# A change to a kernel

A Trainium2 kernel in raw Bass. Each change is traced through the code before it is run; then its result is given, and at the end why.

## The inputs

From the reference program:

~~~python
kernel_name = 'mk_gnn_resnorm_d2_gnn_r8_33d477'
~~~

The reference program's inputs, by name, type and shape:

~~~text
x: float32 [384, 1024]
src: int32 [6528]
dst: int32 [6528]
edge_type_5: int32 [6528]
edge_type_8: int32 [6528]
L0_gnn_edge_type_weights: float32 [4]
L0_gnn_wq: float32 [1024, 1024]
L0_gnn_bq: float32 [1024]
L0_gnn_wk: float32 [1024, 1024]
L0_gnn_bk: float32 [1024]
L0_gnn_wv: float32 [1024, 1024]
L0_gnn_bv: float32 [1024]
L0_gnn_wiq: float32 [1024, 1024]
L0_gnn_biq: float32 [1024]
L0_gnn_wik: float32 [1024, 1024]
L0_gnn_bik: float32 [1024]
L0_gnn_wiv: float32 [1024, 1024]
L0_gnn_biv: float32 [1024]
L0_gnn_wo: float32 [1024, 1024]
L0_gnn_bo: float32 [1024]
L1_gnn_weight: float32 [8, 1024, 1024]
L1_gnn_root: float32 [1024, 1024]
L1_gnn_bias: float32 [1024]
L1_gnn_w_gate: float32 [2048, 1024]
L1_gnn_b_gate: float32 [1024]
~~~

## The kernel

This version passes the check below. Parts that the changes do not touch are left out, as marked.

~~~python
import concourse.bass as bass
from concourse import mybir
from contextlib import ExitStack
F32 = mybir.dt.float32
F32R = mybir.dt.float32r
BF16 = mybir.dt.bfloat16
F16 = mybir.dt.float16
I32 = mybir.dt.int32
ALU = mybir.AluOpType
ACT = mybir.ActivationFunctionType
AX = mybir.AxisListType
P = 128
N = 384
NT = N // P
D = 1024
KT = D // P
H = 16
DH = D // H
E = 6528
EC = E // P
R = 8
EPS = 1e-5
HALF = 512
UNIT = KT * P
RING = 4
# ... lines 26 to 28 left out
U_WO = 6 * KT
U_ROOT = 7 * KT
U_REL = 8 * KT
U_GX = U_REL + R * KT
U_GU = U_GX + KT
UNITS = U_GU + KT
XC = 4
KEY_PIECES = KT - RING
OH = 3
DIGIT_BITS = 3
DIGIT_SLOTS = 4
DIGIT_LIMIT = float(2 ** (DIGIT_BITS * R))
HALVES = ((0, 27), (27, EC))
FIELD = 4096
FIELD_BITS = 12
ABSENT = -1e30
SCORE_SCALE = 1.0 / (DH ** 0.5)
def build(nc, x_nat, x_t, edges, keys_src, keys_dst, type_w, bias_f, bo, bias, b_gate, weights, out):
    ctx = ExitStack()
    with ctx:
# ... lines 49 to 51 left out
        def region(size):
            at = place[0]
            place[0] += (size + 31) // 32 * 32
            return at
        def sb(name, cols, dt, at=None, parts=P):
            size = cols * (2 if dt in (BF16, F16) else 4)
            if at is None:
                at = region(size)
            return nc.alloc_sbuf_tensor_at(name, [parts, cols], dt, offset=at)
        raw = sb("raw", RING * UNIT, F32)
        w_hi = sb("w_hi", RING * UNIT, F32R)
        w_lo = sb("w_lo", RING * UNIT, F32R)
        ACTS = KT * N
        z1 = region(2 * 3 * ACTS * 4)
        z1b = z1 + 3 * ACTS * 4
        z2 = region(4 * ACTS * 4)
# ... lines 68 to 84 left out
        x1h_hi = sb("x1h_hi", ACTS, F32R, z1b)
        x1h_lo = sb("x1h_lo", ACTS, F32R, z1b + ACTS * 4)
# ... lines 87 to 90 left out
        digits = sb("digits", NT * N, I32, z1b + NT * N * 4)
        both_i = sb("both_i", 2 * N, I32, z1b)
        low_i = sb("low_i", N, I32, z1b + 2 * N * 4)
        high_i = sb("high_i", N, I32, z1b + 3 * N * 4)
        key_src = sb("key_src", E, I32, z2)
        key_row = sb("key_row", E, F32, z2)
        key_dst = sb("key_dst", E, I32, z2 + E * 4)
        t2_hi = sb("t2_hi", 2 * ACTS, F32R, z2)
        t2_lo = sb("t2_lo", 2 * ACTS, F32R, z2 + 2 * ACTS * 4)
        a_hi = sb("a_hi", R * NT * N, F32R, z2)
        ut_hi = sb("ut_hi", ACTS, F32R, z2)
        ut_lo = sb("ut_lo", ACTS, F32R, z2 + ACTS * 4)
        result = sb("result", ACTS, F32, z2 + 2 * ACTS * 4)
        mean_hi = sb("mean_hi", 2 * N, F32R, z2 + 3 * ACTS * 4)
        mean_lo = sb("mean_lo", 2 * N, F32R, z2 + 3 * ACTS * 4 + 2 * N * 4)
        x1 = sb("x1", ACTS, F32, z2 + 3 * ACTS * 4)
# ... lines 107 to 113 left out
        src_oh = sb("src_oh", OH * N, BF16, onehots)
# ... lines 115 to 130 left out
        C_SRC, C_DST, C_CODE, C_REL = (i * EC for i in range(4))
        key_col = sb("key_col", EC, F32)
        dup = sb("dup", EC, F32)
# ... lines 134 to 146 left out
        mv = sb("mv", NT * 2, F32)
        rstd = sb("rstd", NT, F32)
# ... lines 149 to 151 left out
        bank = [ctx.enter_context(nc.psum_tensor(f"bank{i}", [P, HALF], F32)) for i in range(8)]
        def sem(name):
            return ctx.enter_context(nc.semaphore(name))
        raw_loaded = [sem(f"raw_loaded{j}") for j in range(RING)]
        hi_split = sem("hi_split")
        lo_split = sem("lo_split")
        unit_done = sem("unit_done")
        x_loaded = [sem(f"x_loaded{c}") for c in range(XC)]
        small_loaded = sem("small_loaded")
        keys_loaded = [sem(f"keys_loaded{c}") for c in range(KEY_PIECES)]
        const_made = sem("const_made")
        x_hi = sem("x_hi")
        x_ready = sem("x_ready")
        f_hi = sem("f_hi")
        f_lo = sem("f_lo")
        rows_cast = sem("rows_cast")
        cols_turned = sem("cols_turned")
        dve = sem("dve")
        oh_ready = sem("oh_ready")
        oh_used = sem("oh_used")
        digits_saved = sem("digits_saved")
        mask_read = sem("mask_read")
        digit_cut = sem("digit_cut")
        digit_taken = sem("digit_taken")
# ... lines 176 to 219 left out
        x1h_hi_made = sem("x1h_hi_made")
        x1h_ready = sem("x1h_ready")
# ... lines 222 to 231 left out
        out_made = sem("out_made")
        stored = sem("stored")
        CODE0 = 4
        def used_after(n):
            half, p = divmod(n, 4)
            return 2 * EC + 4 * sum(b - a for a, b in HALVES[:half]) + (p + 1) * (HALVES[half][1] - HALVES[half][0])
        MASK_GROUPS = (0, 0, 0, 2, 2, 2, 2, 0)
        MASK_BEFORE_K2 = sum(MASK_GROUPS)
        assert (MASK_BEFORE_K2 + KT + 1) * OH == EC
        CNT_BANKS = 4
        def turned(t, half):
            return bank[(4 if t == 2 else 6) + half][:, :].rearrange("p (k n) -> p k n", k=KT // 2)
        def x1t_tile(x1t, t, half):
            return x1t[:, half * (ACTS // 2):(half + 1) * (ACTS // 2)]\
                .rearrange("p (k n) -> p k n", k=KT // 2)[:, :, t * P:(t + 1) * P]
        block = ctx.enter_context(nc.Block())
        @block.sync
        def _(sp):
            for c in range(XC):
                s = slice(c * ACTS // XC, (c + 1) * ACTS // XC)
                sp.dma_start(xt_raw[:, s], x_t[:, s]).then_inc(x_loaded[c], 16)
                if c == 0:
                    sp.dma_start(raw[:, 0:UNIT], weights[0]).then_inc(raw_loaded[0], 16)
            for j in range(1, RING):
                sp.dma_start(raw[:, j * UNIT:(j + 1) * UNIT], weights[j]).then_inc(raw_loaded[j], 16)
            sp.dma_start(bias_col[:, :], bias_f).then_inc(small_loaded, 16)
            sp.dma_start(erow_i[:, :], edges).then_inc(small_loaded, 16)
            sp.dma_start(tw[:, :], type_w.partition_broadcast(P)).then_inc(small_loaded, 16)
            def load(u, j):
                sp.wait_ge(lo_split, u - RING + 1)
                sp.dma_start(raw[:, j * UNIT:(j + 1) * UNIT],
                             weights[bass.ds(u, 1)].rearrange("a p n -> (a p) n")).then_inc(raw_loaded[j], 16)
            for u in range(RING, KT):
                load(u, u % RING)
                for dst, src in ((key_src, keys_src), (key_dst, keys_dst)):
                    piece = slice((u - RING) * E // KEY_PIECES, (u - RING + 1) * E // KEY_PIECES)
                    sp.dma_start(dst[:, piece], src[piece].partition_broadcast(P))\
                      .then_inc(keys_loaded[u - RING], 16)
            with sp.Fori(2, U_WO // RING + 1) as i:
                for j in range(RING):
                    load(i * RING + j, j)
            sp.wait_ge(score_done, H * NT)
            sp.dma_start(x1[:, :], x_nat).then_inc(xres_loaded, 16)
            sp.wait_ge(logit_made, H * NT)
            sp.dma_start(row_bias[:, :], bo.partition_broadcast(P)).then_inc(bo_loaded, 16)
            with sp.Fori(U_WO // RING + 1, U_REL // RING) as i:
                for j in range(RING):
                    load(i * RING + j, j)
            sp.wait_ge(xb_made, 1)
            sp.dma_start(row_bias[:, :], bias.partition_broadcast(P)).then_inc(rb_loaded, 16)
            with sp.Fori(U_REL // RING, UNITS // RING) as i:
                for j in range(RING):
                    load(i * RING + j, j)
            sp.wait_ge(u_made, 2 * NT)
            sp.dma_start(row_bias[:, :], b_gate.partition_broadcast(P)).then_inc(bg_loaded, 16)
            for t in range(NT):
                sp.wait_ge(out_made, t + 1)
                sp.dma_start(out[t], result[:, t * D:(t + 1) * D]).then_inc(stored, 16)
            sp.wait_ge(stored, 16 * NT)
        @block.gpsimd
        def _(pool):
            g = nc.gpsimd
            g.memset(ident[:, :], 0.0).then_inc(const_made, 1)
            g.memset(ones[:, :], 1.0).then_inc(const_made, 1)
            g.memset(nhalf[:, :], -0.5).then_inc(const_made, 1)
            g.iota(iota_i[:, :], pattern=[[1, N]], base=0, channel_multiplier=0).then_inc(const_made, 1)
            g.iota(erow_s[:, 0:P], pattern=[[0, P]], base=CODE0, channel_multiplier=4).then_inc(const_made, 1)
            pool.wait_ge(const_made, 5)
            g.affine_select(out=ident[:, :], in_=ident[:, :], compare_op=ALU.not_equal, fill=1.0, base=0,
                            pattern=[[-1, P]], channel_multiplier=1).then_inc(const_made, 1)
            g.affine_select(out=later[:, :], in_=ones[:, :], compare_op=ALU.is_gt, fill=0.0, base=0,
                            pattern=[[1, P]], channel_multiplier=-1).then_inc(const_made, 1)
            def split_lo(u, j):
                pool.wait_ge(hi_split, u + 1)
                s = slice(j * UNIT, (j + 1) * UNIT)
                g.tensor_tensor(w_lo[:, s], raw[:, s], w_hi[:, s], ALU.subtract).then_inc(lo_split, 1)
            pool.wait_ge(lo_split, 1)
            for j in range(1, RING):
                split_lo(j, j)
            with pool.Fori(1, U_WO // RING + 1) as i:
                for j in range(RING):
                    split_lo(i * RING + j, j)
            for h in range(H):
                b = h % 3
                pool.wait_ge(rsum, h + 1)
                for t in range(NT):
                    s = slice(t * N, (t + 1) * N)
                    r = sm[:, 12 * b + 9 + t:12 * b + 10 + t]
                    g.tensor_scalar(prob[b][:, s], prob[b][:, s], r, 1.0, ALU.mult, ALU.mult).then_inc(prob_ready, 1)
            with pool.Fori(U_WO // RING + 1, U_ROOT // RING) as i:
                for j in range(RING):
                    split_lo(i * RING + j, j)
            for j in range(RING // 2):
                split_lo(U_ROOT + j, j)
            def inv_std(n):
                pool.wait_ge(var_made, n + 1)
                t = n % NT
                g.tensor_tensor(rstd[:, t:t + 1], vare[:, t:t + 1], nhalf[:, t:t + 1],
                                ALU.pow).then_inc(rstd_made, 1)
            for t in range(NT):
                inv_std(t)
            for j in range(RING // 2, RING):
                split_lo(U_ROOT + j, j)
            with pool.Fori(U_ROOT // RING + 1, UNITS // RING) as i:
                for j in range(RING):
                    split_lo(i * RING + j, j)
            for t in range(NT):
                inv_std(NT + t)
        @block.scalar
        def _(act):
            a = nc.scalar
            def split_hi(u, j, i):
                act.wait_ge(raw_loaded[j], 16 * (i + 1))
                s = slice(j * UNIT, (j + 1) * UNIT)
                a.activation(w_hi[:, s], raw[:, s], ACT.Copy).then_inc(hi_split, 1)
            def split_unit(u):
                if u < UNITS:
                    if u >= RING:
                        act.wait_ge(unit_done, u - RING + 1)
                    split_hi(u, u % RING, u // RING)
# ... lines 352 to 363 left out
            def split_next(first_round, j, lead=0):
                act.wait_ge(raw_loaded[j % RING], (first_round + (j - lead) // RING + 2) * 16)
                s = slice(j % RING * UNIT, (j % RING + 1) * UNIT)
                a.activation(w_hi[:, s], raw[:, s], ACT.Copy).then_inc(hi_split, 1)
            with act.Fori(0, 3) as i:
                for j in range(KT):
# ... lines 370 to 383 left out
            for n in range(2 * NT):
                if n // 2 < NT - 1:
                    act.wait_ge(v_summed, n // 2 + 1)
                else:
                    act.wait_ge(unit_done, U_WO)
                a.activation(v2_hi[:, n * HALF:(n + 1) * HALF], bank[n][:, :], ACT.Copy).then_inc(v_hi, 1)
            for u in range(U_WO + RING - 2, U_WO + RING):
                split_unit(u)
            def softmax(h):
                b = h % 3
                act.wait_ge(negmax, h + 1)
                if h >= 3:
                    act.wait_ge(p_turned, NT * (h - 2))
                for t in range(NT):
                    s = slice((h % 2 * NT + t) * N, (h % 2 * NT + t + 1) * N)
                    a.activation(prob[b][:, t * N:(t + 1) * N], logit[:, s], ACT.Exp, scale=SCORE_SCALE,
                                 bias=sm[:, 12 * b + 3 + t:12 * b + 4 + t],
                                 accum_out=sm[:, 12 * b + 6 + t:12 * b + 7 + t]).then_inc(exp_done, 1)
            def take_pt(h):
                b = h % 2
                for m in range(NT):
                    act.wait_ge(p_turned, NT * h + m + 1)
                    if h >= 2 and m == 0:
                        act.wait_ge(pv_done, h - 1)
                    s = slice((b * NT + m) * N, (b * NT + m + 1) * N)
                    a.activation(pt_hi[:, s], bank[4 + m][:, 0:N], ACT.Copy).then_inc(pt_hi_made, 1)
            def take_o(h):
                act.wait_ge(pv_done, h + 1)
                q = slice(DH * (h % 2), DH * (h % 2) + DH)
                s = slice(h // 2 * N, (h // 2 + 1) * N)
                a.activation(o_hi[q, s], bank[7][q, 0:N], ACT.Identity,
                             bias=bias_col[q, 5 * KT + h // 2:5 * KT + h // 2 + 1]).then_inc(o_hi_made, 1)
# ... lines 416 to 433 left out
            def take_x1t(t):
                for half in range(2):
                    act.wait_ge(x1_turned, 2 * t + half + 1)
                    a.activation(x1t_tile(x1t_hi, t, half), turned(t, half), ACT.Copy).then_inc(x1t_hi_made, 1)
# ... lines 438 to 453 left out
                a.activation(rcount[:, r * N:(r + 1) * N], bank[2 + r % CNT_BANKS][:, 0:N],
                             ACT.Copy).then_inc(cnt_taken, 1)
            for t in range(1, NT):
                take_x1t(t)
            for u in range(U_ROOT + RING - 1, U_REL + RING - 1):
                split_unit(u)
                if u == U_ROOT + RING:
                    a.activation(x1h_hi[:, :], x1[:, :], ACT.Copy).then_inc(x1h_hi_made, 1)
            def take_mean(n, k):
                act.wait_ge(mean_scaled, n + 1)
                act.wait_ge(unit_done, n + (U_REL - 1))
                b = k % 2
                a.activation(mean_hi[:, b * N:(b + 1) * N], bank[6 + b][:, 0:N],
                             ACT.Copy).then_inc(mean_hi_made, 1)
# ... lines 468 to 488 left out
        def _(v):
            d = nc.vector
            chained = [0]
            def after(ins):
                chained[0] += 1
                ins.then_inc(dve, 1)
                v.wait_ge(dve, chained[0])
            d.memset(dup_junk[:, :], 0.0).then_inc(f_lo, RING)
            d.memset(sm[:, :], 0.0).then_inc(oh_used, OH)
            d.memset(rstd[:, :], 0.0).then_inc(mean_ready, 1)
            for c in range(XC):
                s = slice(c * ACTS // XC, (c + 1) * ACTS // XC)
                v.wait_ge(x_hi, c + 1)
                d.tensor_tensor(xt_lo[:, s], xt_raw[:, s], xt_hi[:, s], ALU.subtract).then_inc(x_ready, 1)
                if c == 0:
                    v.wait_ge(hi_split, 1)
                    d.tensor_tensor(w_lo[:, 0:UNIT], raw[:, 0:UNIT], w_hi[:, 0:UNIT],
                                    ALU.subtract).then_inc(lo_split, 1)
            v.wait_ge(small_loaded, 48)
            v.wait_ge(const_made, 5)
# ... lines 509 to 518 left out
            v.wait_ge(tw_act, 1)
            d.tensor_scalar(tw2[:, :], tw2[:, :], 1.0, None, ALU.add).then_inc(tw_dve, 1)
            v.wait_ge(tw_act, 2)
            v.wait_ge(tw_dve, 2)
# ... lines 523 to 531 left out
            power8 = w_digit[:, :].bitcast(F32)
            def take_tile(u, j):
                v.wait_ge(f_hi, u + 1)
                d.scalar_tensor_tensor(t1_lo[:, bass.ds(u * N, N)], bank[j % RING][:, 0:N],
                                       bias_col[:, bass.ds(u, 1)], t1_hi[:, bass.ds(u * N, N)],
                                       ALU.add, ALU.subtract).then_inc(f_lo, 1)
            for u in range(KT):
                take_tile(u, u)
                if u >= RING:
                    v.wait_ge(keys_loaded[u - RING], 2 * 16)
                    s = slice((u - RING) * E // KEY_PIECES, (u - RING + 1) * E // KEY_PIECES)
                    after(d.scalar_tensor_tensor(key_row[:, s], key_src[:, s], float(N), key_dst[:, s],
                                                 ALU.mult, ALU.add))
            def find_later(c):
                d.scalar_tensor_tensor(dup_junk[:, :], key_row[:, bass.ds(c * P, P)],
                                       key_col[:, bass.ds(c, 1)], later[:, :],
                                       ALU.is_equal, ALU.mult, accum_out=dup[:, bass.ds(c, 1)])\
                 .then_inc(dve, 1)
            def one_hots(c, n, slot, w, w_at):
                v.wait_ge(oh_used, n + 1)
                s = slice(slot * N, (slot + 1) * N)
                d.tensor_scalar(src_oh[:, s], iota16[:, :], cols[:, bass.ds(c + C_SRC, 1)], None,
                                ALU.is_equal).then_inc(oh_ready, 1)
                d.tensor_scalar(dst_oh[:, s], iota16[:, :], cols[:, bass.ds(c + C_DST, 1)],
                                w[:, bass.ds(c + w_at, 1)], ALU.is_equal, ALU.mult).then_inc(oh_ready, 1)
            chained0 = chained[0]
            with v.Fori(1, 3) as i:
                for j in range(KT):
                    c0 = i * (OH * KT) + (j - KT) * OH
                    for c in range(OH):
                        one_hots(c0 + c, c0 + c, c, power8, 0)
                    take_tile(i * KT + j, j)
                    for c in range(OH):
                        v.wait_ge(dve, c0 + (c + chained0))
                        find_later(c0 + c)
            chained[0] += 2 * OH * KT
            for c in range(2 * OH * KT, EC):
                one_hots(c, c, c % OH, power8, 0)
                v.wait_ge(dve, chained[0])
                find_later(c)
                chained[0] += 1
            v.wait_ge(dve, chained[0])
            after(d.scalar_tensor_tensor(w_code[:, :], dup[:, :], 0.0, cols[:, C_CODE:C_CODE + EC],
                                         ALU.is_equal, ALU.mult))
            def take_tile2(u, j):
                v.wait_ge(f_hi, u + (U_F2 + 1))
                d.scalar_tensor_tensor(t2_lo[:, bass.ds(u * N, N)], bank[j % RING][:, 0:N],
                                       bias_col[:, bass.ds(u + U_F2, 1)],
                                       t2_hi[:, bass.ds(u * N, N)],
                                       ALU.add, ALU.subtract).then_inc(f_lo, 1)
            for j in range(KT):
                if j == 2:
# ... lines 584 to 620 left out
            def take_v_lo(n):
                s = slice(n * HALF, (n + 1) * HALF)
                v.wait_ge(v_hi, n + 1)
                d.tensor_tensor(v2_lo[:, s], bank[n][:, :], v2_hi[:, s],
                                ALU.subtract).then_inc(v_ready, 1)
            def logits(h):
                b = h % 3
# ... lines 628 to 637 left out
                d.tensor_scalar(sm[:, 12 * b + 3:12 * b + 6], sm[:, 12 * b:12 * b + 3], -SCORE_SCALE, None,
                                ALU.mult).then_inc(negmax, 1)
            def sums(h):
                b = h % 3
                v.wait_ge(exp_done, NT * (h + 1))
                d.reciprocal(sm[:, 12 * b + 9:12 * b + 12], sm[:, 12 * b + 6:12 * b + 9]).then_inc(rsum, 1)
            def take_pt_lo(h):
                b = h % 2
                for m in range(NT):
                    v.wait_ge(pt_hi_made, NT * h + m + 1)
                    s = slice((b * NT + m) * N, (b * NT + m + 1) * N)
                    d.tensor_tensor(pt_lo[:, s], bank[4 + m][:, 0:N], pt_hi[:, s],
                                    ALU.subtract).then_inc(pt_ready, 1)
            def take_o_lo(h):
                v.wait_ge(o_hi_made, h + 1)
                q = slice(DH * (h % 2), DH * (h % 2) + DH)
                s = slice(h // 2 * N, (h // 2 + 1) * N)
                d.scalar_tensor_tensor(o_lo[q, s], bank[7][q, 0:N], bias_col[q, 5 * KT + h // 2:5 * KT + h // 2 + 1],
                                       o_hi[q, s], ALU.add, ALU.subtract).then_inc(o_ready, 1)
            for n in range(4):
                take_v_lo(n)
# ... lines 659 to 684 left out
            d.tensor_copy(dup_junk[:, 0:1], sm[:, 0:1]).then_inc(xb_made, 1)
            def row_stats(t, half, src):
                after(d.bn_stats(stats[:, 12 * t + 6 * half:12 * t + 6 * half + 6],
                                 src[:, t * D + half * HALF:t * D + (half + 1) * HALF]))
            def norm_stats(t):
                after(d.bn_aggr(mv[:, 2 * t:2 * t + 2], stats[:, 12 * t:12 * t + 12]))
                d.tensor_scalar(vare[:, t:t + 1], mv[:, 2 * t + 1:2 * t + 2], EPS, None,
                                ALU.add).then_inc(var_made, 1)
            def apply_norm(t):
                v.wait_ge(rstd_made, t + 1)
                s = slice(t * D, (t + 1) * D)
                d.tensor_scalar(x1[:, s], x1[:, s], mv[:, 2 * t:2 * t + 1], rstd[:, t:t + 1],
                                ALU.subtract, ALU.mult).then_inc(x1_made, 1)
            def take_x1t_lo(t):
                for half in range(2):
                    v.wait_ge(x1t_hi_made, 2 * t + half + 1)
                    d.tensor_tensor(x1t_tile(x1t_lo, t, half), turned(t, half), x1t_tile(x1t_hi, t, half),
                                    ALU.subtract).then_inc(x1t_ready, 1)
            for t in range(NT):
                if t < NT - 1:
                    v.wait_ge(wo_summed, t + 1)
                else:
                    v.wait_ge(unit_done, U_ROOT)
                for half in range(2):
                    s = slice(t * D + half * HALF, t * D + (half + 1) * HALF)
                    d.tensor_tensor(x1[:, s], bank[2 * t + half][:, :], x1[:, s], ALU.add).then_inc(res_made, 1)
                v.wait_ge(res_made, 2 * (t + 1))
                for half in range(2):
# ... lines 713 to 723 left out
            def general_counts():
                waited = [0]
                def then(ins):
                    waited[0] += 1
                    ins.then_inc(general, 1)
                    v.wait_ge(general, waited[0])
                for p in range(R // 2):
                    weight = w_rel[:, p * EC:(p + 1) * EC]
                    rel = cols[:, C_REL:C_REL + EC]
                    then(d.tensor_scalar(weight, rel, float(2 * p + 1), float(FIELD), ALU.is_equal, ALU.mult))
                    then(d.scalar_tensor_tensor(weight, rel, float(2 * p), weight, ALU.is_equal, ALU.add))
                def decode(n):
                    half, p = divmod(n, 4)
                    for t in range(NT):
                        m = n * NT + t
                        v.wait_ge(hist_cast, m + 1)
                        both = both_i[:, (m % 2) * N:(m % 2 + 1) * N]
                        then(d.tensor_scalar(low_i[:, :], both, FIELD - 1, None, ALU.bitwise_and))
                        d.tensor_scalar(high_i[:, :], both, FIELD_BITS, None, ALU.logical_shift_right)\
                         .then_inc(hist_decoded, 1)
                        v.wait_ge(hist_decoded, m + 1)
                        for r, part in ((2 * p, low_i), (2 * p + 1, high_i)):
                            q = a_cnt[:, (r * NT + t) * N:(r * NT + t + 1) * N]
                            if half == 0:
                                ins = d.tensor_copy(q, part[:, :])
                            else:
                                ins = d.tensor_tensor(q, q, part[:, :], ALU.add)
                            then(ins)
                used = 2 * EC
                for n in range(8):
                    half, p = divmod(n, 4)
                    c0, c1 = HALVES[half]
                    with v.Fori(0, (c1 - c0) // OH) as i:
                        for j in range(OH):
                            one_hots(i * OH + (c0 + j), i * OH + (used + j), j, w_rel, p * EC)
                    used += c1 - c0
                    if n >= 1:
                        decode(n - 1)
                decode(7)
                d.memset(dup_junk[:, 0:1], 0.0).then_inc(a_made, 1)
                v.wait_ge(a_hi_made, 1)
                d.tensor_tensor(a_lo[:, :], a_cnt[:, :], a_hi[:, :], ALU.subtract).then_inc(a_ready, 1)
            v.wait_ge(counted_made, 1)
            stands = v.value_load(counted[0:1, 0:1], min_val=0, max_val=1)
            with v.If(stands == 0):
                general_counts()
            for t in range(1, NT):
                take_x1t_lo(t)
            v.wait_ge(cnt_taken, R)
            after(d.tensor_scalar(rcount[:, :], rcount[:, :], 1.0, None, ALU.max))
            d.reciprocal(rcount[:, :], rcount[:, :]).then_inc(rc_made, 1)
            v.wait_ge(x1h_hi_made, 1)
            d.tensor_tensor(x1h_lo[:, :], x1[:, :], x1h_hi[:, :], ALU.subtract).then_inc(x1h_ready, 1)
            v.wait_ge(rc_made, 1)
            with v.Fori(0, R) as r:
                for k in range(KT):
                    n = r * KT + (k + 1)
                    b = k % 2
                    v.wait_ge(agg_done, n)
                    d.tensor_tensor(bank[6 + b][:, 0:N], bank[6 + b][:, 0:N], rcount[:, bass.ds(r * N, N)],
                                    ALU.mult).then_inc(mean_scaled, 1)
                    v.wait_ge(mean_hi_made, n)
                    d.tensor_tensor(mean_lo[:, b * N:(b + 1) * N], bank[6 + b][:, 0:N],
                                    mean_hi[:, b * N:(b + 1) * N], ALU.subtract).then_inc(mean_ready, 1)
            v.wait_ge(rb_loaded, 16)
            for n in range(2 * NT):
# ... lines 790 to 794 left out
                d.tensor_tensor(u_nat[:, s], bank[n][:, :], row_bias[:, (n % 2) * HALF:(n % 2 + 1) * HALF],
                                ALU.add).then_inc(u_made, 1)
            for k in range(KT):
                v.wait_ge(ut_hi_made, k + 1)
                s = slice(k * N, (k + 1) * N)
                d.tensor_tensor(ut_lo[:, s], bank[6 + k % 2][:, 0:N], ut_hi[:, s],
                                ALU.subtract).then_inc(ut_ready, 1)
            v.wait_ge(unit_done, U_GX)
            after(d.tensor_tensor(x1[:, :], x1h_hi[:, :], x1h_lo[:, :], ALU.add))
            v.wait_ge(bg_loaded, 16)
            for t in range(NT):
                s = slice(t * D, (t + 1) * D)
                v.wait_ge(tanh_made, t + 1)
                after(d.tensor_tensor(gated[:, s], gated[:, s], x1[:, s], ALU.subtract))
                after(d.tensor_tensor(fixed[:, s], gated[:, s], row_bias[:, :], ALU.mult))
                after(d.scalar_tensor_tensor(fixed[:, s], x1[:, s], 2.0, fixed[:, s], ALU.mult, ALU.add))
            for t in range(NT):
                for half in range(2):
                    s = slice(t * D + half * HALF, t * D + (half + 1) * HALF)
                    v.wait_ge(z_summed, 2 * t + half + 1)
                    after(d.tensor_tensor(result[:, s], bank[2 * t + half][:, :], gated[:, s], ALU.mult))
                    after(d.tensor_tensor(result[:, s], result[:, s], fixed[:, s], ALU.add))
                    row_stats(t, half, result)
                norm_stats(t)
                s = slice(t * D, (t + 1) * D)
                v.wait_ge(rstd_made, NT + t + 1)
                d.tensor_scalar(result[:, s], result[:, s], mv[:, 2 * t:2 * t + 1], rstd[:, t:t + 1],
                                ALU.subtract, ALU.mult).then_inc(out_made, 1)
        @block.tensor
        def _(pe):
            mm = nc.tensor.matmul
            def three(dst, l_hi, l_lo, r_hi, r_lo, start, stop):
                mm(dst, l_hi, r_hi, start=start, stop=False)
                mm(dst, l_hi, r_lo, start=False, stop=False)
                return mm(dst, l_lo, r_hi, start=False, stop=stop)
            def f_unit(u, j, src_hi, src_lo, at, piecewise=False, halfway=None):
                pe.wait_ge(lo_split, u + 1)
                for k in range(KT):
                    if halfway and k == KT // 2:
                        halfway()
                    if piecewise and k % (KT // XC) == 0:
                        pe.wait_ge(x_ready, k // (KT // XC) + 1)
                    w = slice((j % RING) * UNIT + k * P, (j % RING) * UNIT + (k + 1) * P)
                    m = bass.ds(at + k * N, N)
                    last = three(bank[j % RING][:, 0:N], w_hi[:, w], w_lo[:, w], src_hi[:, m], src_lo[:, m],
                                 k == 0, k == KT - 1)
                last.then_inc(unit_done, 1)
            pe.wait_ge(f_lo, 1)
            f_unit(0, 0, xt_hi, xt_lo, 0, piecewise=True)
            pe.wait_ge(rows_cast, 4)
            pe.wait_ge(const_made, 7)
            for n in range(4):
                nc.tensor.transpose(bank[7][:, n * EC:(n + 1) * EC], erow_f[:, n * P:(n + 1) * P],
                                    ident[0:EC, 0:EC]).then_inc(cols_turned, 1)
# ... lines 849 to 851 left out
            def chunk(n, slot, start, stop, first=4):
                pe.wait_ge(oh_ready, (n + 1) * 2)
                m = slice(slot * N, (slot + 1) * N)
                for t in range(NT):
                    last = mm(bank[first + t][:, 0:N], src_oh[:, slot * N + t * P:slot * N + (t + 1) * P],
                              dst_oh[:, m], start=start, stop=stop)
                last.then_inc(oh_used, 1)
# ... lines 859 to 873 left out
                def mask_chunks():
                    for n in groups.pop(0):
                        if n == 0:
                            pe.wait_ge(digits_saved, NT)
                        chunk(EC + n, n % OH, n == 0, False)
# ... lines 879 to 891 left out
            def scores(h):
                q = slice(DH * (h % 2), DH * (h % 2) + DH)
                for t in range(NT):
# ... lines 895 to 902 left out
                    three(bank[m % 4][:, 0:N], t2_hi[q, sq], t2_lo[q, sq], t2_hi[q, sk], t2_lo[q, sk],
                          True, True).then_inc(score_done, 1)
            def turn_p(h):
                b = h % 3
# ... lines 907 to 917 left out
            def weigh_v(h):
                b = h % 2
                if h >= 1:
                    pe.wait_ge(o_ready, h)
                for m in range(NT):
                    pe.wait_ge(pt_ready, NT * h + m + 1)
                    sv = slice(m * D + h // 2 * P, m * D + (h // 2 + 1) * P)
                    s = slice((b * NT + m) * N, (b * NT + m + 1) * N)
                    last = three(bank[7][:, 0:N], v2_hi[:, sv], v2_lo[:, sv], pt_hi[:, s], pt_lo[:, s],
                                 m == 0, m == NT - 1)
                last.then_inc(pv_done, 1)
            def n_tile(w0, l_hi, l_lo, at, t, start, stop):
                s = slice(at + t * P, at + (t + 1) * P)
                for half in range(2):
                    w = slice(w0 + half * HALF, w0 + (half + 1) * HALF)
                    last = three(bank[2 * t + half][:, :], l_hi[:, s], l_lo[:, s], w_hi[:, w],
                                 w_lo[:, w], start, stop)
                return last
            def n_unit(u, l_hi, l_lo, k, start, stop, wait_tile=None, at=0):
                pe.wait_ge(lo_split, u + 1)
                for t in range(NT):
                    if wait_tile:
                        wait_tile(t)
                    last = n_tile(u % RING * UNIT, l_hi, l_lo, at + k * N, t, start, stop)
                last.then_inc(unit_done, 1)
            for t in range(NT):
# ... lines 944 to 947 left out
                for k in range(2):
                    if t == 0:
                        pe.wait_ge(lo_split, U_V2 + k + 1)
                    last = n_tile(k * UNIT, t1_hi, t1_lo, 2 * ACTS + k * N, t, k == 0, False)
                    if t == NT - 1:
# ... lines 953 to 958 left out
            for t in range(NT):
                for k in range(KT - 2, KT):
                    if t == 0:
                        pe.wait_ge(lo_split, U_V2 + k + 1)
                    last = n_tile(k % RING * UNIT, t1_hi, t1_lo, 2 * ACTS + k * N, t, False, k == KT - 1)
                    if t == NT - 1 and k < KT - 1:
                        last.then_inc(unit_done, 1)
                last.then_inc(v_summed if t < NT - 1 else unit_done, 1)
            for i in range(H + 4):
                if i < H:
                    scores(i)
                else:
                    k = i - H
                    pe.wait_ge(logit_made, NT * H)
                    pe.wait_ge(o_ready, 2 * k + 2)
                    pe.wait_ge(lo_split, U_WO + k + 1)
                    n_tile(k * UNIT, o_hi, o_lo, k * N, 0, k == 0, False)
                if 3 <= i < H + 3:
# ... lines 977 to 982 left out
            for k in range(4):
                n_tile(k * UNIT, o_hi, o_lo, k * N, 2, k == 0, False).then_inc(unit_done, 1)
            for k in range(4, KT - 2):
                pe.wait_ge(o_ready, 2 * k + 2)
                n_unit(U_WO + k, o_hi, o_lo, k, False, False)
            pe.wait_ge(o_ready, H)
            for t in range(NT):
                for k in range(KT - 2, KT):
                    if t == 0:
                        pe.wait_ge(lo_split, U_WO + k + 1)
                    last = n_tile(k % RING * UNIT, o_hi, o_lo, k * N, t, False, k == KT - 1)
                    if t == NT - 1 and k < KT - 1:
# ... lines 995 to 999 left out
            def turn_x1(t):
                pe.wait_ge(x1_made, t + 1)
                for half in range(2):
                    for q in range(KT // 2):
                        k = half * (KT // 2) + q
                        last = nc.tensor.transpose(turned(t, half)[:, q, :], x1[:, t * D + k * P:t * D + (k + 1) * P],
                                                   ident[:, :])
                    last.then_inc(x1_turned, 1)
# ... lines 1008 to 1010 left out
            def count(r, with_lo):
                if r >= CNT_BANKS:
                    pe.wait_ge(cnt_taken, r - CNT_BANKS + 1)
                dst = bank[2 + r % CNT_BANKS][:, 0:N]
                for t in range(NT):
                    m = slice((r * NT + t) * N, (r * NT + t + 1) * N)
                    last = mm(dst, ones_r[:, :], a_hi[:, m], start=t == 0, stop=t == NT - 1 and not with_lo)
                if with_lo:
                    for t in range(NT):
                        m = slice((r * NT + t) * N, (r * NT + t + 1) * N)
                        last = mm(dst, ones_r[:, :], a_lo[:, m], start=False, stop=t == NT - 1)
                last.then_inc(cnt_summed, 1)
# ... lines 1023 to 1063 left out
            def sum_edges(k, at, with_lo):
                dst = bank[6 + k % 2][:, 0:N]
                for s_ in range(NT):
                    s = slice(s_ * D + k * P, s_ * D + (k + 1) * P)
                    m = slice(at + s_ * N, at + (s_ + 1) * N) if isinstance(at, int) else bass.ds(at + s_ * N, N)
                    mm(dst, x1h_hi[:, s], a_hi[:, m], start=s_ == 0, stop=False)
                    if with_lo:
                        mm(dst, x1h_hi[:, s], a_lo[:, m], start=False, stop=False)
                    last = mm(dst, x1h_lo[:, s], a_hi[:, m], start=False, stop=s_ == NT - 1)
                last.then_inc(agg_done, 1)
            def relations(with_lo):
                def aggregate(n, k, at):
                    pe.wait_ge(mean_ready, n)
                    sum_edges(k, at, with_lo)
                def weigh_mean(n, k):
                    pe.wait_ge(mean_ready, n + 2)
                    pe.wait_ge(lo_split, n + (U_REL + 1))
                    for t in range(NT):
                        last = n_tile(k % RING * UNIT, mean_hi, mean_lo, k % 2 * N, t, False, False)
                    last.then_inc(unit_done, 1)
# ... lines 1084 to 1134 left out
def kernel(**inputs):
# ... lines 1136 to 1142 left out
    def f_order(w):
        return w.reshape(kt, p, kt, p).transpose(0, 3, 2, 1).reshape(kt, p, d)
    def n_order(w):
        return w.reshape(kt, p, d)
# ... lines 1147 to 1164 left out
    args = [nc.dram_tensor(k, v.shape, mybir.dt.from_np(v.dtype), kind="ExternalInput").ap()
            for k, v in arrays.items()]
    out = nc.dram_tensor("out_dram", (nt, p, d), mybir.dt.float32, kind="ExternalOutput").ap()
# ... lines 1168 to 1171 left out
~~~

## The check

Each version is built for the chip and then run in the instruction-level simulator with its race detector on. The run must end, and the outputs must be finite and agree with the reference within bounds. A version can fail by a data race, a semaphore race, a deadlock, NaN or inf, wrong values, a read of memory that it has not written, or a refusal by the build. The simulator fills memory that was never written with NaN and refuses most reads of bytes that still belong to an earlier tile.

## Change 1, to the kernel above

~~~diff
--- before.py
+++ after.py
@@ -33,7 +33,8 @@
 U_GU = U_GX + KT
 UNITS = U_GU + KT
 XC = 4
-KEY_PIECES = KT - RING
+WARM_UP = 28
+KEY_PIECES = 4
 OH = 3
 DIGIT_BITS = 3
 DIGIT_SLOTS = 4
@@ -94,7 +95,9 @@
         high_i = sb("high_i", N, I32, z1b + 3 * N * 4)
         key_src = sb("key_src", E, I32, z2)
         key_row = sb("key_row", E, F32, z2)
-        key_dst = sb("key_dst", E, I32, z2 + E * 4)
+        KEYS = E // KEY_PIECES
+        key_dst = [sb(f"key_dst{c}", KEYS, I32, z2 + (E + c * KEYS) * 4 if c < KEY_PIECES - 1 else z1 + 2 * ACTS * 4)
+                   for c in range(KEY_PIECES)]
         t2_hi = sb("t2_hi", 2 * ACTS, F32R, z2)
         t2_lo = sb("t2_lo", 2 * ACTS, F32R, z2 + 2 * ACTS * 4)
         a_hi = sb("a_hi", R * NT * N, F32R, z2)
@@ -160,12 +163,14 @@
         small_loaded = sem("small_loaded")
         keys_loaded = [sem(f"keys_loaded{c}") for c in range(KEY_PIECES)]
         const_made = sem("const_made")
+        warm_zeros = sem("warm_zeros")
         x_hi = sem("x_hi")
         x_ready = sem("x_ready")
         f_hi = sem("f_hi")
         f_lo = sem("f_lo")
         rows_cast = sem("rows_cast")
         cols_turned = sem("cols_turned")
+        dup_found = sem("dup_found")
         dve = sem("dve")
         oh_ready = sem("oh_ready")
         oh_used = sem("oh_used")
@@ -261,13 +266,15 @@
                 sp.wait_ge(lo_split, u - RING + 1)
                 sp.dma_start(raw[:, j * UNIT:(j + 1) * UNIT],
                              weights[bass.ds(u, 1)].rearrange("a p n -> (a p) n")).then_inc(raw_loaded[j], 16)
-            for u in range(RING, KT):
+            for u in range(RING, RING + 2 * KEY_PIECES):
                 load(u, u % RING)
-                for dst, src in ((key_src, keys_src), (key_dst, keys_dst)):
-                    piece = slice((u - RING) * E // KEY_PIECES, (u - RING + 1) * E // KEY_PIECES)
-                    sp.dma_start(dst[:, piece], src[piece].partition_broadcast(P))\
-                      .then_inc(keys_loaded[u - RING], 16)
-            with sp.Fori(2, U_WO // RING + 1) as i:
+                c, half = divmod(u - RING, 2)
+                piece = slice(c * E // KEY_PIECES, (c + 1) * E // KEY_PIECES)
+                if half == 0:
+                    sp.dma_start(key_src[:, piece], keys_src[piece].partition_broadcast(P)).then_inc(keys_loaded[c], 16)
+                else:
+                    sp.dma_start(key_dst[c][:, :], keys_dst[piece].partition_broadcast(P)).then_inc(keys_loaded[c], 16)
+            with sp.Fori(2 + 2 * KEY_PIECES // RING - 1, U_WO // RING + 1) as i:
                 for j in range(RING):
                     load(i * RING + j, j)
             sp.wait_ge(score_done, H * NT)
@@ -284,10 +291,11 @@
                     load(i * RING + j, j)
             sp.wait_ge(u_made, 2 * NT)
             sp.dma_start(row_bias[:, :], b_gate.partition_broadcast(P)).then_inc(bg_loaded, 16)
-            for t in range(NT):
-                sp.wait_ge(out_made, t + 1)
-                sp.dma_start(out[t], result[:, t * D:(t + 1) * D]).then_inc(stored, 16)
-            sp.wait_ge(stored, 16 * NT)
+            for n in range(2 * NT):
+                sp.wait_ge(out_made, n + 1)
+                sp.dma_start(out[n // 2][:, n % 2 * HALF:(n % 2 + 1) * HALF],
+                             result[:, n * HALF:(n + 1) * HALF]).then_inc(stored, 16)
+            sp.wait_ge(stored, 16 * 2 * NT)
         @block.gpsimd
         def _(pool):
             g = nc.gpsimd
@@ -332,9 +340,11 @@
                 inv_std(t)
             for j in range(RING // 2, RING):
                 split_lo(U_ROOT + j, j)
-            with pool.Fori(U_ROOT // RING + 1, UNITS // RING) as i:
+            with pool.Fori(U_ROOT // RING + 1, UNITS // RING - 1) as i:
                 for j in range(RING):
                     split_lo(i * RING + j, j)
+            for j in range(RING - 1):
+                split_lo(UNITS - RING + j, j)
             for t in range(NT):
                 inv_std(NT + t)
         @block.scalar
@@ -457,7 +467,7 @@
                 take_x1t(t)
             for u in range(U_ROOT + RING - 1, U_REL + RING - 1):
                 split_unit(u)
-                if u == U_ROOT + RING:
+                if u == U_ROOT + RING - 1:
                     a.activation(x1h_hi[:, :], x1[:, :], ACT.Copy).then_inc(x1h_hi_made, 1)
             def take_mean(n, k):
                 act.wait_ge(mean_scaled, n + 1)
@@ -493,9 +503,11 @@
                 chained[0] += 1
                 ins.then_inc(dve, 1)
                 v.wait_ge(dve, chained[0])
+            d.memset(src_oh[:, 0:N], 0.0).then_inc(warm_zeros, 1)
             d.memset(dup_junk[:, :], 0.0).then_inc(f_lo, RING)
             d.memset(sm[:, :], 0.0).then_inc(oh_used, OH)
             d.memset(rstd[:, :], 0.0).then_inc(mean_ready, 1)
+            d.memset(dup[:, :], 0.0).then_inc(dup_found, 1)
             for c in range(XC):
                 s = slice(c * ACTS // XC, (c + 1) * ACTS // XC)
                 v.wait_ge(x_hi, c + 1)
@@ -535,18 +547,20 @@
                 d.scalar_tensor_tensor(t1_lo[:, bass.ds(u * N, N)], bank[j % RING][:, 0:N],
                                        bias_col[:, bass.ds(u, 1)], t1_hi[:, bass.ds(u * N, N)],
                                        ALU.add, ALU.subtract).then_inc(f_lo, 1)
+            def make_keys(c):
+                v.wait_ge(keys_loaded[c], 2 * 16)
+                s = slice(c * E // KEY_PIECES, (c + 1) * E // KEY_PIECES)
+                after(d.scalar_tensor_tensor(key_row[:, s], key_src[:, s], float(N), key_dst[c][:, :],
+                                             ALU.mult, ALU.add))
             for u in range(KT):
                 take_tile(u, u)
-                if u >= RING:
-                    v.wait_ge(keys_loaded[u - RING], 2 * 16)
-                    s = slice((u - RING) * E // KEY_PIECES, (u - RING + 1) * E // KEY_PIECES)
-                    after(d.scalar_tensor_tensor(key_row[:, s], key_src[:, s], float(N), key_dst[:, s],
-                                                 ALU.mult, ALU.add))
+            make_keys(0)
             def find_later(c):
+                v.wait_ge(dup_found, c + 1)
                 d.scalar_tensor_tensor(dup_junk[:, :], key_row[:, bass.ds(c * P, P)],
                                        key_col[:, bass.ds(c, 1)], later[:, :],
                                        ALU.is_equal, ALU.mult, accum_out=dup[:, bass.ds(c, 1)])\
-                 .then_inc(dve, 1)
+                 .then_inc(dup_found, 1)
             def one_hots(c, n, slot, w, w_at):
                 v.wait_ge(oh_used, n + 1)
                 s = slice(slot * N, (slot + 1) * N)
@@ -554,23 +568,23 @@
                                 ALU.is_equal).then_inc(oh_ready, 1)
                 d.tensor_scalar(dst_oh[:, s], iota16[:, :], cols[:, bass.ds(c + C_DST, 1)],
                                 w[:, bass.ds(c + w_at, 1)], ALU.is_equal, ALU.mult).then_inc(oh_ready, 1)
-            chained0 = chained[0]
-            with v.Fori(1, 3) as i:
-                for j in range(KT):
-                    c0 = i * (OH * KT) + (j - KT) * OH
-                    for c in range(OH):
-                        one_hots(c0 + c, c0 + c, c, power8, 0)
-                    take_tile(i * KT + j, j)
-                    for c in range(OH):
-                        v.wait_ge(dve, c0 + (c + chained0))
-                        find_later(c0 + c)
-            chained[0] += 2 * OH * KT
+            def tile_and_chunks(u, c0, j):
+                for c in range(OH):
+                    one_hots(c0 + c, c0 + c, c, power8, 0)
+                take_tile(u, j)
+                for c in range(OH):
+                    find_later(c0 + c)
+            for j in range(KT):
+                tile_and_chunks(KT + j, j * OH, j)
+                if 1 <= j < KEY_PIECES:
+                    make_keys(j)
+            with v.Fori(0, KT // RING) as i:
+                for j in range(RING):
+                    tile_and_chunks(i * RING + (2 * KT + j), i * (RING * OH) + (KT + j) * OH, j)
             for c in range(2 * OH * KT, EC):
                 one_hots(c, c, c % OH, power8, 0)
-                v.wait_ge(dve, chained[0])
                 find_later(c)
-                chained[0] += 1
-            v.wait_ge(dve, chained[0])
+            v.wait_ge(dup_found, EC + 1)
             after(d.scalar_tensor_tensor(w_code[:, :], dup[:, :], 0.0, cols[:, C_CODE:C_CODE + EC],
                                          ALU.is_equal, ALU.mult))
             def take_tile2(u, j):
@@ -769,11 +783,11 @@
                 general_counts()
             for t in range(1, NT):
                 take_x1t_lo(t)
+            v.wait_ge(x1h_hi_made, 1)
+            d.tensor_tensor(x1h_lo[:, :], x1[:, :], x1h_hi[:, :], ALU.subtract).then_inc(x1h_ready, 1)
             v.wait_ge(cnt_taken, R)
             after(d.tensor_scalar(rcount[:, :], rcount[:, :], 1.0, None, ALU.max))
             d.reciprocal(rcount[:, :], rcount[:, :]).then_inc(rc_made, 1)
-            v.wait_ge(x1h_hi_made, 1)
-            d.tensor_tensor(x1h_lo[:, :], x1[:, :], x1h_hi[:, :], ALU.subtract).then_inc(x1h_ready, 1)
             v.wait_ge(rc_made, 1)
             with v.Fori(0, R) as r:
                 for k in range(KT):
@@ -808,6 +822,10 @@
                 after(d.tensor_tensor(gated[:, s], gated[:, s], x1[:, s], ALU.subtract))
                 after(d.tensor_tensor(fixed[:, s], gated[:, s], row_bias[:, :], ALU.mult))
                 after(d.scalar_tensor_tensor(fixed[:, s], x1[:, s], 2.0, fixed[:, s], ALU.mult, ALU.add))
+            v.wait_ge(hi_split, UNITS)
+            v.wait_ge(lo_split, UNITS - 1)
+            s = slice((RING - 1) * UNIT, RING * UNIT)
+            d.tensor_tensor(w_lo[:, s], raw[:, s], w_hi[:, s], ALU.subtract).then_inc(lo_split, 1)
             for t in range(NT):
                 for half in range(2):
                     s = slice(t * D + half * HALF, t * D + (half + 1) * HALF)
@@ -818,8 +836,10 @@
                 norm_stats(t)
                 s = slice(t * D, (t + 1) * D)
                 v.wait_ge(rstd_made, NT + t + 1)
-                d.tensor_scalar(result[:, s], result[:, s], mv[:, 2 * t:2 * t + 1], rstd[:, t:t + 1],
-                                ALU.subtract, ALU.mult).then_inc(out_made, 1)
+                for half in range(2):
+                    s = slice(t * D + half * HALF, t * D + (half + 1) * HALF)
+                    d.tensor_scalar(result[:, s], result[:, s], mv[:, 2 * t:2 * t + 1], rstd[:, t:t + 1],
+                                    ALU.subtract, ALU.mult).then_inc(out_made, 1)
         @block.tensor
         def _(pe):
             mm = nc.tensor.matmul
@@ -839,6 +859,10 @@
                     last = three(bank[j % RING][:, 0:N], w_hi[:, w], w_lo[:, w], src_hi[:, m], src_lo[:, m],
                                  k == 0, k == KT - 1)
                 last.then_inc(unit_done, 1)
+            pe.wait_ge(warm_zeros, 1)
+            with pe.Fori(0, WARM_UP // 4):
+                for _ in range(4):
+                    mm(bank[7][:, 0:N], src_oh[:, 0:P], src_oh[:, 0:N], start=True, stop=True)
             pe.wait_ge(f_lo, 1)
             f_unit(0, 0, xt_hi, xt_lo, 0, piecewise=True)
             pe.wait_ge(rows_cast, 4)
~~~

### Trace

1. The diff in order.
- Constants: `WARM_UP = 28`; `KEY_PIECES = 4`, equal to the old `KT - RING` = 4.
- `key_dst` becomes four I32 tiles of `KEYS` = 1632 columns (6528 bytes); tile 3 moves to `z1 + 2 * ACTS * 4`.
- Semaphores `warm_zeros` and `dup_found` are added.
- SP: key pieces are spread over loads 4 to 11, the Fori starts at 3, and stores go by halves.
- Pool: `split_lo` of unit 143 is dropped; DVE does it late.
- ACT: `x1h_hi` is made one split earlier.
- DVE: memsets of `src_oh` slot 0 and `dup`; `make_keys`; `find_later` on `dup_found`; a changed loop; `x1h_lo` earlier; two `out_made` increments per tile.
- PE: 28 warm-up matmuls into `bank[7]`.

2. Key loads. For u = 4..11, `divmod(u - RING, 2)` gives c = 0,0,1,1,2,2,3,3. Even steps load `key_src` and odd steps load `key_dst[c]`, so each `keys_loaded[c]` receives 32 and is waited at `2 * 16`, the full count of both DMAs. The Fori start is 2 + 8//4 - 1 = 3, so the next unit is 12. The end, 48//4 + 1 = 13, is unchanged. No unit is skipped or loaded twice.

3. Can `make_keys` starve? `make_keys(3)` needs the DMA behind load(11), which waits `lo_split` >= 8. Pool's split of unit 7 needs ACT's split of unit 7, which needs `unit_done` >= 4. Of `f_lo`, units 0 to 3 need only the initial credit of RING from `dup_junk`'s memset. DVE has by then taken tile 11, so these units are long finished. There is no cycle.

4. Does each key exist before its use? `make_keys(0)` gives columns 0..1631. Chunks 0..5 (up to column 767) are used before `make_keys(1)`, which runs after j=1 and reaches 3263. Chunks 6..8 precede `make_keys(2)`, and chunks 9..11 end at 1535. After j=3 all 6528 columns exist, and chunk 12 (columns 1536..1663) comes at j=4. `after(...)` waits for each key write before the next `find_later`.

5. Space under `key_dst`. Tiles 0..2 occupy z2+26112 to z2+45696, below the region end of 49152. Tile 3 occupies z1+24576 to z1+31104. The allocation line of `t1_hi` is left out; if it starts at z1, its tiles 16..20 (1536 bytes each) lie here. Can ACT write tile 16 before `make_keys(3)` has read? Unit 16 reuses bank 0 after tile 12's `f_lo`, by the RING credit scheme, though the exact PE wait is not printed. `take_tile(12)` is issued after `make_keys(3)`'s own `dve` wait, so the read has finished.
If the spot instead held `xt_raw`, load(11) follows `unit_done` >= 4, and unit 0 waited for `x_ready` up to 4, so its readers are done. Other early tenants of that spot would be in lines left out.

6. t2 over the keys: `t2_hi` tile k covers `key_row` chunks 3k..3k+2. Unit 24+k needs tile 20+k taken, by which time chunks to about 35+3k have been issued, with completions through one fewer waited by the `dup_found` chain. `t2_lo` is DVE's own write, after the `w_code` wait on `dup_found` >= 52. Ordered.

7. DVE loop counts. j = 0..7 gives u = 8..15 and c0 = 0,3,..,21. Fori i=0: u = 16..19, c0 = 24..33. Fori i=1: u = 20..23, c0 = 36..45. The tail does 48, 49, 50. Bank is `j % RING` with u = 16+j, hence bank 0 for unit 16. Slots stay c mod 3.
`dup_found` starts at 1 from the memset; `find_later(c)` waits c+1 and increments to c+2; after chunk 50 it stands at 52 = `EC + 1`. The `dve` count now moves only through `after`, which keeps `chained` exact; no printed line uses the removed increments. The memset of `dup` precedes every accumulator write with a wait between.

8. Warm-up. DVE zeroes `src_oh[:, 0:N]` and PE waits `warm_zeros` >= 1. Operands are BF16, stationary 128 columns, moving 384, output 384 fp32, within one bank. 28 // 4 = 7 trips of four. Does `one_hots(0)` overwrite `src_oh` under a reader? It follows `take_tile(7)`, which needs PE's unit 7; the Trainium skill says matmuls complete in program order, so warm-ups are finished. `bank[7]` is next written by PE's own transposes, and the first reader waits on `cols_turned`. Each group begins with start=True, so no bits leak. Other early uses of the `onehots` bytes, if any, are in left-out allocation lines.

9. The last split. UNITS = 144. Pool's Fori(15, 35) covers units 60..139, then 140, 141, 142. `lo_split` reaches 143, and DVE waits for 143 and for `hi_split` 144 before making it 144. The two incrementing engines are therefore ordered. ACT's split of 143 waits `unit_done` >= 140, so PE is off slot 3 before either write, and raw's load was awaited there.
Deadlock question: do `hi_split` 144 or `tanh_made` depend on DVE's later work? Units up to 139 need `ut_ready`, issued earlier by DVE, and Pool's splits. `tanh_made` belongs to the u path, since `b_gate` and `bank` enter later. ACT's tail is left out; nothing printed makes it wait for `var_made` or `out_made`. `z_summed` is waited only after the split. SP's greatest load wait is 140. No cycle.

10. `x1h_hi` one split earlier. The loop starts at u = 59 = `U_ROOT + RING - 1`, so the branch is still reached. It now follows `unit_done` >= 56 rather than 57. All Wo units are numbered 55 or less, and root unit 56 reads x1t, which later units also need and so cannot lie under x1h. Does the write hit `low_i`, `both_i` or `digits` while DVE reads? ACT has earlier copied the counts with `cnt_taken`, which need A finished, hence DVE's decode. `x1` is complete because `take_x1t(2)` waited on the transpose of `x1_made`.

11. `x1h_lo` before `cnt_taken`. DVE waits `x1h_hi_made`, and ACT's increment follows its rcount copies in program order, so nothing is lost by dropping behind `cnt_taken`. `rc_made` is still waited before `rcount` is read.

12. Stores. `out_made` rises to 6; SP waits n+1 for n = 0..5 and stores columns n*512, which match t*D + half*HALF. `stored` ends at 96 = 16 * 2 * 3. The mean and rstd waits are above both halves. The halves are disjoint.

13. Weighing. Every count agrees: 32 per piece, 52, 144, 6 and 96. The riskiest new access is `key_dst[3]` inside z1. It is closed against later writes by `make_keys(3)` preceding `take_tile(12)`, and against early x reads by `unit_done` 4 behind load(11). The rest of the risk is in unseen aliases of that spot and of `src_oh`. The forecast is that the version passes.

Verdict before the run: it passes the check (chance of passing: 83 in 100).

### Result

The version passed the check.

## Why change 1 passed

A near version failed with a data race:

~~~text
RaceCondition: Single-core race (core 0)
WRITE(src_oh_96) without proper synchronization with prior op WRITE(key_dst_79) that updates keys_loaded3 to 32, but this WRITE only waited on keys_loaded3 >= 0. The prior op is SDMA packets on HWDGE queue of SP (qSPDynamicHW) engines 0,1,2,3,4,5,6,7,8,9,10,11,12,13,14,15 (#26 on engine 0).
Prior Instruction I-168 :  SP DMACopy out=[dt.int32@key_dst_79_set+4896:[[6528, 128], [1, 1632]]] in=[dt.int32@keys_dst_set+4896:[[0, 128], [1, 1632]]] queue=qSPDynamicHW mode=Copy oob_is_err=True cce_op=AluOpType.bypass single_packet=False ant_dge_precooked=True  update:S[keys_loaded3]+=16
[cut]
~~~

From that version to this one:

~~~diff
--- before.py
+++ after.py
@@ -96,5 +96,7 @@
         key_src = sb("key_src", E, I32, z2)
         key_row = sb("key_row", E, F32, z2)
-        key_dst = sb("key_dst", E, I32, z2 + E * 4)
+        KEYS = E // KEY_PIECES
+        key_dst = [sb(f"key_dst{c}", KEYS, I32, z2 + (E + c * KEYS) * 4 if c < KEY_PIECES - 1 else z1 + 2 * ACTS * 4)
+                   for c in range(KEY_PIECES)]
         t2_hi = sb("t2_hi", 2 * ACTS, F32R, z2)
         t2_lo = sb("t2_lo", 2 * ACTS, F32R, z2 + 2 * ACTS * 4)
@@ -269,6 +271,8 @@
                 c, half = divmod(u - RING, 2)
                 piece = slice(c * E // KEY_PIECES, (c + 1) * E // KEY_PIECES)
-                dst, src = ((key_src, keys_src), (key_dst, keys_dst))[half]
-                sp.dma_start(dst[:, piece], src[piece].partition_broadcast(P)).then_inc(keys_loaded[c], 16)
+                if half == 0:
+                    sp.dma_start(key_src[:, piece], keys_src[piece].partition_broadcast(P)).then_inc(keys_loaded[c], 16)
+                else:
+                    sp.dma_start(key_dst[c][:, :], keys_dst[piece].partition_broadcast(P)).then_inc(keys_loaded[c], 16)
             with sp.Fori(2 + 2 * KEY_PIECES // RING - 1, U_WO // RING + 1) as i:
                 for j in range(RING):
@@ -547,5 +551,5 @@
                 v.wait_ge(keys_loaded[c], 2 * 16)
                 s = slice(c * E // KEY_PIECES, (c + 1) * E // KEY_PIECES)
-                after(d.scalar_tensor_tensor(key_row[:, s], key_src[:, s], float(N), key_dst[:, s],
+                after(d.scalar_tensor_tensor(key_row[:, s], key_src[:, s], float(N), key_dst[c][:, :],
                                              ALU.mult, ALU.add))
             for u in range(KT):
~~~

The easiest break is where the last quarter of the destination keys lies. `z2` is `region(4 * ACTS * 4)`, 49152 bytes. The single `key_dst` starts at 26112 and is 26112 bytes long, so it ends at 52224, 3072 bytes past the region. The near version's message names SP's DMA into its piece 3 (element 4896, 1632 columns) and an unordered write of `src_oh`. The line giving `onehots` is left out, but the message implies that those bytes overlap.

The old kernel had the same overhang. There all four `keys_loaded` waits stood in the first `take_tile` loop, before any `one_hots`. Now `make_keys(3)` comes after `tile_and_chunks` for j = 3, so `one_hots` writes `src_oh` first. The message's "only waited on keys_loaded3 >= 0" fits that; the exact DVE instruction is not named (likely one of these).

Here pieces 0 to 2 end at 45696, inside `z2`, and piece 3 sits at `z1 + 2 * ACTS * 4`, bytes 24576 to 31104 of `z1`. `make_keys(3)` waits for 32 and finishes before `take_tile(12)`, which likely gates tile 16, the first later tenant if `t1_hi` starts at `z1`.

The deciding rule comes from the message: a write over a DMA's destination must be ordered after that DMA's completion. The DMA page agrees that only the full 16 per DMA means landed.

The trace in hindsight. The forecast was right. Step 5 decided it: tiles 0 to 2 end at 45696, "below the region end of 49152", and tile 3 is read before `take_tile(12)`. It did not notice that the old single `key_dst` ran 3072 bytes past that end, which is why the tile was moved. Step 8 left the link open with "Other early uses of the `onehots` bytes".

Step 5 rested on the unprinted place of `t1_hi` and `xt_raw` and on PE's unprinted `f_lo` wait; steps 8, 9 and 10 also leaned on left-out lines. The pass settles these doubts for the simulator only on the paths that it executed; a chip was not run.

To carry over. When waits for a DMA are moved later past other writes, add up the byte end of its destination against its region, because an overhang that the old order made harmless can become a race with the next buffer.
